# A change to a kernel

A Trainium2 kernel in Tile for eight cores. Each change is traced through the code before it is run; then its result is given, and at the end why.

## The inputs

From the reference program:

~~~python
kernel_name = 'mk_prb_d2_jaxref_r4_4eaf77'
~~~

The reference program's inputs, by name, type and shape, before any split over the cores:

~~~text
L0_attn_x: bfloat16 [8, 512, 256]
L0_attn_W_qkv: bfloat16 [256, 768]
L0_attn_b_qkv: bfloat16 [768]
L0_ffn_centroids: bfloat16 [8, 256]
L0_ffn_ln_g: bfloat16 [8, 256]
L0_ffn_ln_b: bfloat16 [8, 256]
L0_ffn_w1: bfloat16 [8, 1024, 256]
L0_ffn_b1: bfloat16 [8, 1024]
L0_ffn_w2: bfloat16 [8, 256, 1024]
L0_ffn_b2: bfloat16 [8, 256]
L1_attn_Wqkv_w: bfloat16 [768, 256]
L1_attn_Wqkv_b: bfloat16 [768]
L1_attn_conv_w: bfloat16 [256, 256, 3]
L1_attn_conv_b: bfloat16 [256]
L1_attn_out_w: bfloat16 [256, 256]
L1_attn_out_b: bfloat16 [256]
L1_ffn_U1: bfloat16 [256, 64]
L1_ffn_V1: bfloat16 [64, 1024]
L1_ffn_b1: bfloat16 [1024]
L1_ffn_U2: bfloat16 [1024, 64]
L1_ffn_V2: bfloat16 [64, 256]
L1_ffn_b2: bfloat16 [256]
~~~

## The kernel

This version passes the check below. Parts that the changes do not touch are left out, as marked.

~~~python
import struct
from concourse import mybir
import concourse.bass as bass
F32 = mybir.dt.float32
BF = mybir.dt.bfloat16
I32 = mybir.dt.int32
U32 = mybir.dt.uint32
F16 = mybir.dt.float16
AF = mybir.ActivationFunctionType
ALU = mybir.AluOpType
AX = mybir.AxisListType
NEG = -1e30
SHIFT0 = 30.0
CAP = 112
ALL8 = [list(range(8))]
# ... lines 16 to 21 left out
def fill(eng, ap, bits):
    return eng.memset(ap.bitcast(F32), struct.unpack("<f", struct.pack("<HH", bits, bits))[0])
# ... lines 24 to 26 left out
class Plan:
    LAT, TICK, BUSY, FAST, SLOW, SWITCH = 0.24, 3.413, 3060, 0.512e-3, 0.833e-3, 128
    def __init__(self, bufs):
        self.free = dict(P=0.0, V=0.0, A=0.0, G=0.0)
        self.slots = [0.0] * bufs
# ... lines 32 to 37 left out
        self.order = []
    def add(self, name, fn, deps=(), after=(), pe=(), post=(), pool=0, prio=0, lat=0.0, par=None):
        if pe and not isinstance(pe, (list, tuple)):
            pe = [(pe, 1.0, "f")]
        self.items.append((name, fn, tuple(deps), tuple(after), pe, tuple(post), pool, prio, lat, par))
    def start(self, it):
        name, fn, deps, after, pe, post, pool, prio, lat, par = it
        t = 0.0
        for d in deps:
# ... lines 47 to 49 left out
        if pe or not post:
            if par is not None and self.last[0] is not None and self.last[0] != par and pe[0][2] == "r":
                return max(t, self.last[1])
            return max(t, self.free["P"] + (0.0 if not pe or pe[0][2] == self.kind else 0.1))
        return t
    def run(self):
        while self.items:
            best = []
            for i, it in enumerate(self.items):
                if all(d in self.done for d in it[2]) and all(d in self.done for d in it[3]):
                    par = it[9]
                    beside = par is not None and self.last[0] is not None and self.last[0] != par
# ... lines 62 to 65 left out
            name, fn, deps, after, pe, post, pool, prio, lat, par = self.items.pop(i)
            fn()
            self.order.append((name, fn))
            if post and not pe:
                t = max(t, self.free[post[0][0]])
            if pe:
# ... lines 72 to 78 left out
                t = max(t + 0.02, self.free["P"])
                self.free["P"] = t
# ... lines 81 to 87 left out
def kernel(tc, ins, outs):
    nc = tc.nc
    PE, V, A, G = nc.tensor, nc.vector, nc.scalar, nc.gpsimd
# ... lines 91 to 93 left out
    order = tc.manual_schedule(engines={mybir.EngineType.PE, mybir.EngineType.DVE, mybir.EngineType.Activation, mybir.EngineType.Pool})
    order.__enter__()
    def nosync(later, earlier):
        tc.add_manual_dep(
            later.ins, earlier.ins.name,
            mybir.DependencyInfo(mybir.DependencyClass.NoSync, mybir.DependencyReason.DATA),
            reason="order")
    with tc.sbuf_pool(name="cst", bufs=1) as cp, \
# ... lines 102 to 115 left out
        fill(V, rows[:], 0)
# ... lines 117 to 150 left out
        v1 = cp.tile([64, 1024], BF, name="v1")
        nc.sync.dma_start(out=v1[:], in_=ins["L1_ffn_V1"][:, :])
# ... lines 153 to 161 left out
        fill(V, ones[:], B_ONE)
# ... lines 163 to 168 left out
        G.affine_select(out=ident[:], in_=ones[:], pattern=[[1, 128]], compare_op=ALU.is_equal, fill=0.0, base=0, channel_multiplier=-1)
        fill(V, wp0[:, :, :, 16:32], 0)
        fill(V, v32[:, :, :, 16:32], B_ONE)
        desc = cp.tile([128, 4, 8], F32, name="desc")
        G.iota(desc[:], pattern=[[0, 4], [-1, 8]], base=8, channel_multiplier=0, allow_small_or_imprecise_dtypes=True)
        eoff = cp.tile([1, 4, 8], BF, name="eoff")
        G.iota(eoff[:], pattern=[[0, 4], [CAP, 8]], base=0, channel_multiplier=0, allow_small_or_imprecise_dtypes=True)
        earlier = cp.tile([128, 128], BF, name="earlier")
        G.affine_select(out=earlier[:], in_=ones[:], pattern=[[1, 128]], compare_op=ALU.is_gt, fill=0.0, base=0, channel_multiplier=-1)
        slots = cp.tile([128, 8 * CAP], F16, name="slots")
        G.iota(slots[:], pattern=[[1, 8 * CAP]], base=0, channel_multiplier=0, allow_small_or_imprecise_dtypes=True)
        xT = wk.tile([128, 2, 512], BF, name="xT")
        vec = cp.tile([128, NR], F32, name="vec")
        st = wk.tile([128, 4, 6], F32, name="st")
# ... lines 183 to 185 left out
        for hb in range(2):
# ... lines 187 to 196 left out
            for t in (2 * hb, 2 * hb + 1):
                V.bn_stats(out=st[:, t, :], in_=x[:, t, :])
        for t in range(4):
            V.bn_aggr(out=mv[:, t, :], in_=st[:, t, :])
        ve = wk.tile([128, 4], F32, name="ve")
        V.tensor_scalar(out=ve[:], in0=mv[:, :, 1], scalar1=EPS, scalar2=None, op0=ALU.add)
        ve2 = wk.tile([128, 4], F32, name="ve2")
        V.tensor_scalar(out=ve2[:], in0=mv[:, :, 1], scalar1=1.0 + EPS, scalar2=EPS * EPS, op0=ALU.mult, op1=ALU.add)
        rstd = wk.tile([128, 4], F32, name="rstd")
        G.tensor_tensor(out=rstd[:], in0=ve[:], in1=mhalf[:], op=ALU.pow)
        s2 = wk.tile([128, 4], F32, name="s2")
        glast_const = G.tensor_tensor(out=s2[:], in0=ve2[:], in1=mhalf[:], op=ALU.pow)
        for k in range(2):
            G.tensor_copy(wp0[:, k, :, 0:16], w0[:, k, 0:512].rearrange("p (h d) -> p h d", d=16))
# ... lines 211 to 220 left out
        V.tensor_tensor(out=muc[:], in0=bcast(mv[:, :, 0], 8), in1=csum[:].unsqueeze(1).to_broadcast([128, 4, 8]), op=ALU.mult)
        V.tensor_tensor(out=aff[:], in0=pr[:], in1=muc[:], op=ALU.subtract)
        mx = wk.tile([128, 4], F32, name="mx")
        V.tensor_reduce(out=mx[:], in_=aff[:], axis=AX.X, op=ALU.max)
        eq = wk.tile([128, 4, 8], F32, name="eq")
        V.tensor_tensor(out=eq[:], in0=aff[:], in1=bcast(mx[:], 8), op=ALU.is_equal)
        xn = wk.tile([128, 4, 256], BF, name="xn")
        nmr = wk.tile([128, 4], F32, name="nmr")
        V.scalar_tensor_tensor(out=nmr[:], in0=mv[:, :, 0], scalar=-1.0, in1=rstd[:], op0=ALU.mult, op1=ALU.mult)
        for t in range(2):
            A.activation(out=xn[:, t, :], in_=x[:, t, :], func=AF.Identity, bias=nmr[:, t:t + 1], scale=rstd[:, t:t + 1])
        V.tensor_tensor(out=eq[:], in0=eq[:], in1=desc[:], op=ALU.mult)
        cm = wk.tile([128, 4], F32, name="cm")
        V.tensor_reduce(out=cm[:], in_=eq[:], axis=AX.X, op=ALU.max)
        oh = wk.tile([128, 4, 8], BF, name="oh")
        V.tensor_tensor(out=oh[:], in0=desc[:], in1=bcast(cm[:], 8), op=ALU.is_equal)
# ... lines 237 to 253 left out
        V.tensor_scalar(out=hn[:, 0, :], in0=x[:, 0, :], scalar1=mv[:, 0, 0:1], scalar2=s2[:, 0:1], op0=ALU.subtract, op1=ALU.mult)
        pos = wk.tile([128, 4, 8], F32, name="pos")
        V.tensor_tensor(out=pos[:], in0=pc[:], in1=oh[:], op=ALU.mult)
        ixs = wk.tile([128, 4], F32, name="ixs")
        V.tensor_reduce(out=ixs[:], in_=pos[:], axis=AX.X, op=ALU.add)
        S = wk.tile([128, 4, 8, CAP], BF, tag="b1", name="S")
        for t in range(4):
            V.tensor_scalar(out=S[:, t].rearrange("p e c -> p (e c)"), in0=slots[:], scalar1=ixs[:, t:t + 1], scalar2=None, op0=ALU.is_equal)
# ... lines 262 to 265 left out
        A.copy(vec[:], tpv[:])
        qkT = wk.tile([128, 2, 4, 512], BF, tag="b3", name="qkT0")
        qT, kT = qkT[:, 0], qkT[:, 1]
        def proj0(g, ek=V, eq_=A):
            for dst, off, bias, eng in ((kT, 512, R_K0, ek), (qT, 0, R_Q0, eq_)):
# ... lines 271 to 273 left out
                if eng is A:
                    A.activation(out=dst[:, g, :], in_=p[:], func=AF.Identity, bias=vec[:, bias + g:bias + g + 1], scale=1.0)
                else:
                    V.tensor_scalar(out=dst[:, g, :], in0=p[:], scalar1=vec[:, bias + g:bias + g + 1], scalar2=None, op0=ALU.add)
# ... lines 278 to 290 left out
        for k in range(2):
            for eh in range(2):
                p = ps_m.tile([128, 4, CAP], F32, tag="m", name="pd")
                for t in range(4):
                    PE.matmul(p[:], lhsT=hn[:, t, k * 128:(k + 1) * 128], rhs=S[:, t, eh * 4:eh * 4 + 4, :], start=(t == 0), stop=(t == 3))
# ... lines 296 to 299 left out
        with tc.collective(replica_groups=ALL8, shared_outs=[recv[:]], sems=1) as cc:
            inc = cc.remote_dma_broadcast_einops(
                recv.rearrange("p r k c -> p r (k c)"), disp.rearrange("p s k c -> p s (k c)"),
                remote_sem=cc.sems[0], rearrange="R P S F -> S P R F")
            cc.wait_inc(cc.sems[0], inc, acquire=[recv[:]])
        zl = wk.tile([128, 4], F32, name="zl")
        V.tensor_tensor(out=zl[:], in0=mx[:], in1=rstd[:], op=ALU.mult)
        alpha = wk.tile([128, 4], F32, name="alpha")
        A.activation(out=alpha[:], in_=zl[:], func=AF.Tanh, bias=0.0, scale=0.5)
        V.tensor_scalar(out=alpha[:], in0=alpha[:], scalar1=0.5, scalar2=0.5, op0=ALU.mult, op1=ALU.add)
        ixm = wk.tile([128, 4], F32, name="ixm")
        V.tensor_scalar(out=ixm[:], in0=ixs[:], scalar1=float(8 * CAP - 1), scalar2=None, op0=ALU.min)
# ... lines 312 to 315 left out
        w2T = wk.tile([128, 8, 256], BF, name="w2T")
        rx = wk.tile([128, 4, 256], F32, name="rx")
        G.tensor_tensor(out=rx[:], in0=x[:], in1=xn[:], op=ALU.add)
# ... lines 319 to 323 left out
        fill(G, wp1[:, :, :, 16:32], 0)
        cwp = cp.tile([128, 3, 2, 16, 32], BF, name="cwp")
        cwpf = cwp.rearrange("p a k h e -> p a k (h e)")
        fill(G, cwp[:, :, :, :, 16:32], 0)
        v4 = cp.tile([128, 4, 8, 2, 32], BF, name="v4")
        fill(G, v4[:], 0)
        negT = cp.tile([128, 2, 128], BF, name="negT")
        fill(G, negT[:], 0)
        G.affine_select(out=negT[:], in_=negT[:], pattern=[[0, 2], [1, 128]], compare_op=ALU.is_ge, fill=NEG, base=0, channel_multiplier=-1)
        negN = cp.tile([128, 512], BF, name="negN")
        fill(G, negN[:], 0)
        G.affine_select(out=negN[:, 384:512], in_=negN[:, 384:512], pattern=[[-1, 128]], compare_op=ALU.is_ge, fill=NEG, base=0, channel_multiplier=1)
        nident = cp.tile([128, 128], BF, name="nident")
        G.tensor_scalar(out=nident[:], in0=ident[:], scalar1=-1.0, scalar2=None, op0=ALU.mult)
# ... lines 338 to 340 left out
        fill(G, mpb[:], 0)
        hot = cp.tile([128, 4, 32], BF, name="hot")
        G.memset(hot[:], 1.0)
        G.affine_select(out=hot[:], in_=hot[:], pattern=[[1, 4], [-1, 32]], compare_op=ALU.is_equal, fill=0.0, base=0, channel_multiplier=0)
        G.memset(hot[:, 0, 4:32], 1.0)
        spread = cp.tile([128, 2, 4, 2, 16], BF, name="spread")
        idq = ident.rearrange("p (c s) -> p c s", s=32)
        for o in range(2):
            for c in range(0, 4, 2):
                G.tensor_copy(spread[:, o, c:c + 2], idq[:, c ^ 2:(c ^ 2) + 2, 2 * o:2 * o + 2].unsqueeze(3).to_broadcast([128, 2, 2, 16]))
        ctx1 = wk.tile([128, 2, 514], BF, name="ctx1")
        G.memset(ctx1[:, :, 0:1], 0.0)
        G.memset(ctx1[:, :, 513:514], 0.0)
        kz1 = wk.tile([128, 16, 512], BF, name="kz1")
        fill(G, kz1[:], 0)
        obs = cp.tile([128, 256], F32, name="obs")
        G.tensor_tensor(out=obs[:], in0=ob[:], in1=fb2[:], op=ALU.add)
        x1 = wk.tile([128, 4, 256], F32, name="x1")
        rd0 = wk.tile([128, 4, 16], F32, name="rd0")
        rh = wk.tile([128, 2, 8, CAP], BF, name="rh")
        hT = wk.tile([128, 8, 8, CAP], BF, tag="b2", name="hT")
        ysend = wk.tile([CAP, 8, 256], BF, name="ysend")
        yret = nc.dram_tensor("yret", [8 * CAP, 256], BF, kind="Internal")
        yg = [wk.tile([128, 256], BF, name=f"yg{t}") for t in range(4)]
        plan = Plan(6)
        Ps0, o0 = {}, {}
        n0c, fc = [0], [0.0]
        def score0(g, kt, pi):
            n0c[0] += 1
            ss = [ps_m.tile([128, 512], F32, tag="m", name="s0") for _ in range(2)]
            for i, hh in enumerate(PAIRS[pi]):
                PE.matmul(ss[i][:], lhsT=kT[32 * hh:32 * hh + 32, g, kt * 128:(kt + 1) * 128],
                          rhs=qT[32 * hh:32 * hh + 32, g, :], start=True, stop=True)
            P = pp.tile([128, 2, 512], BF, tag="P", bufs=8, name="P0")
            for i in range(2):
                A.activation(out=P[:, i, :], in_=ss[i][:], func=AF.Exp, bias=0.0, scale=1.0)
            Ps0[g, kt, pi] = P
        def value0(g, kt):
            if kt == 0:
                o0[g] = ps_o.tile([128, 512], F32, tag="o", name="o0")
            for hh in range(4):
                PE.matmul(o0[g][32 * hh:32 * hh + 32, :], lhsT=v32[:, kt, 4 * g + hh, :], rhs=Ps0[g, kt, hh % 2][:, hh // 2, :],
                          start=(kt == 0), stop=(kt == 3), skip_group_check=True)
        def norm0(g):
            T = pp.tile([128, 16, 32], F32, tag="T0", bufs=2, name="T0")
            V.transpose(out=T[:], in_=o0[g][:].rearrange("p (j m) -> p m j", m=16))
            V.reciprocal(out=rd0[:, g, :], in_=T[:, :, 16])
            at = pp.tile([128, 256], F32, tag="at", bufs=2, name="at")
            V.tensor_tensor(out=at[:].rearrange("p (m d) -> p m d", d=16), in0=T[:, :, 0:16], in1=bcast(rd0[:, g, :], 16), op=ALU.mult)
            G.tensor_tensor(out=rx[:, g, :], in0=rx[:, g, :], in1=at[:], op=ALU.add)
        def proj0_one(g, isq):
            p = ps_m.tile([128, 512], F32, tag="m", name="pqk")
            dst, off, bias = (qT, 0, R_Q0) if isq else (kT, 512, R_K0)
            for k in range(2):
                PE.matmul(p[:], lhsT=wp0f[:, k, off + g * 128: off + (g + 1) * 128], rhs=xnT[:, k, :], start=(k == 0), stop=(k == 1))
            V.tensor_scalar(out=dst[:, g, :], in0=p[:], scalar1=vec[:, bias + g:bias + g + 1], scalar2=None, op0=ALU.add)
        for t in range(4):
            plan.add(("projv", t), lambda t=t: projv(t), pe=512, post=[("V", 0.45)], pool=1, prio=9)
        for g in (2, 3):
            for q in (0, 1):
                plan.add(("proj0", g, q), lambda g=g, q=q: proj0_one(g, q), pe=1024, post=[("V", 0.6)], pool=1, prio=4)
        prev = None
        for g in range(4):
            for kt in range(4):
                for pi in range(2):
                    plan.add(("s0", g, kt, pi), lambda g=g, kt=kt, pi=pi: score0(g, kt, pi),
                             deps=[("proj0", g, q) for q in (0, 1)] if g >= 2 else [], after=([prev] if prev else []) + ([("v0", (4 * g + kt - 3) // 4, (kt - 3) % 4)] if 4 * g + kt >= 3 else []),
                             pe=[(512, 0.5, "r")], post=[("A", 0.93)], pool=2, prio=lambda: 8 if n0c[0] * 16.0 < 20 * fc[0] + 16 else 3, par=pi)
                    prev = ("s0", g, kt, pi)
                plan.add(("v0", g, kt), lambda g=g, kt=kt: value0(g, kt),
                         deps=[("s0", g, kt, 0), ("s0", g, kt, 1), ("projv", kt)] + ([("n0", g - 2)] if g >= 2 else []),
                         after=[("v0", g, kt - 1)] if kt else ([("v0", g - 1, 3)] if g else []), pe=[(512, 1.0, "c")], prio=8.5)
            plan.add(("n0", g), lambda g=g: norm0(g), deps=[("v0", g, 3)], post=[("V", 1.3), ("G", 0.5)], prio=5)
        def ew1(k):
            tp = ps_m.tile([128, 8, 128], BF, tag="m", name="tw1")
            for f in range(8):
                PE.transpose(tp[:, f, :], w1n[:, f, k * 128:(k + 1) * 128], ident[:])
            V.tensor_copy(w1T[:, k, :], tp[:].rearrange("p f c -> p (f c)"))
        def ew2(h):
            tp = ps_m.tile([128, 4, 2, 128], BF, tag="m", name="tw2")
            for f in range(4):
                for k in range(2):
                    PE.transpose(tp[:, f, k, :], w2n[:, k, (4 * h + f) * 128:(4 * h + f + 1) * 128], ident[:])
            V.tensor_copy(w2T[:, 4 * h:4 * h + 4, :], tp[:].rearrange("p f k c -> p f (k c)"))
        def scale_recv():
            for k in range(2):
                V.tensor_scalar(out=rh[:, k], in0=recv[:, :, k, :], scalar1=vec[:, R_LG + k:R_LG + k + 1], scalar2=vec[:, R_LB + k:R_LB + k + 1], op0=ALU.mult, op1=ALU.add)
        def ffn1(ch, f):
            fc[0] += 0.5
            p = ps_m.tile([128, 4, CAP], F32, tag="m", name="pf1")
            for k in range(2):
                PE.matmul(p[:], lhsT=w1T[:, k, f * 128:(f + 1) * 128], rhs=rh[:, k, ch * 4:ch * 4 + 4, :], start=(k == 0), stop=(k == 1))
            V.tensor_scalar(out=hT[:, f, ch * 4:ch * 4 + 4, :], in0=p[:], scalar1=vec[:, R_B1 + f:R_B1 + f + 1], scalar2=0.0, op0=ALU.add, op1=ALU.max)
        def ffn2(r):
            fc[0] += 1.0
            p = ps_m.tile([CAP, 256], F32, tag="m", name="pf2")
            for f in range(8):
                PE.matmul(p[:], lhsT=hT[:, f, r, :], rhs=w2T[:, f, :], start=(f == 0), stop=(f == 7))
            V.tensor_tensor(out=ysend[:, r, :], in0=p[:], in1=b2e[0:CAP, :], op=ALU.add)
        def send_back():
            yret3 = yret[:, :].rearrange("(r p) d -> p r d", p=CAP)
            with tc.collective(replica_groups=ALL8, shared_outs=[yret3], sems=1) as cc:
                inc = cc.remote_dma_broadcast_einops(
                    yret3, ysend[:], remote_sem=cc.sems[0], rearrange="R P S F -> S P R F")
                cc.wait_inc(cc.sems[0], inc, acquire=[yret3])
        def gather(t):
            G.indirect_dma_start(out=yg[t][:], out_offset=None, in_=yret[:, :], in_offset=bass.IndirectOffsetOnAxis(ap=ixi[t][:], axis=0))
# ... lines 448 to 452 left out
        plan.add("rh", scale_recv, deps=["recv"], post=[("V", 1.2)], prio=7)
        for ch in range(2):
            for f in range(8):
                plan.add(("f1", ch, f), lambda ch=ch, f=f: ffn1(ch, f), deps=["rh", ("ew1", 0), ("ew1", 1)], pe=896, post=[("V", 0.55)], pool=1, prio=7)
            for r in range(4 * ch, 4 * ch + 4):
                plan.add(("f2", r), lambda r=r: ffn2(r), deps=[("f1", ch, f) for f in range(8)] + [("ew2", 0), ("ew2", 1)], pe=2048, post=[("V", 0.35)], pool=1, prio=7)
        plan.add("ret", send_back, deps=[("f2", r) for r in range(8)], post=[("G", 3.0)], prio=8)
        for t in range(4):
            plan.add(("yg", t), lambda t=t: gather(t), deps=["ret"], after=[("yg", t - 1)] if t else [], post=[("G", 1.0)], lat=2.2, prio=8)
# ... lines 462 to 492 left out
        xn1 = wk.tile([128, 4, 256], BF, name="xn1")
        xn1T = wk.tile([128, 2, 512], BF, name="xn1T")
        def l1_stats(t):
            V.scalar_tensor_tensor(out=x1[:, t, :], in0=yg[t][:], scalar=alpha[:, t:t + 1], in1=rx[:, t, :], op0=ALU.mult, op1=ALU.add)
            V.bn_stats(out=st1[:, t, :], in_=x1[:, t, :])
            V.bn_aggr(out=mv1[:, t, :], in_=st1[:, t, :])
        def l1_rstd(hb):
            a, b = 2 * hb, 2 * hb + 2
            V.tensor_scalar(out=ve1[:, a:b], in0=mv1[:, a:b, 1], scalar1=EPS, scalar2=None, op0=ALU.add)
            G.tensor_tensor(out=rs1[:, a:b], in0=ve1[:, a:b], in1=mhalf[:, a:b], op=ALU.pow)
            if hb:
                V.scalar_tensor_tensor(out=nm1[:, a:b], in0=mv1[:, a:b, 0], scalar=-1.0, in1=rs1[:, a:b], op0=ALU.mult, op1=ALU.mult)
        def l1_norm(t):
            if t < 2:
                V.tensor_scalar(out=xn1[:, t, :], in0=x1[:, t, :], scalar1=mv1[:, t, 0:1], scalar2=rs1[:, t:t + 1], op0=ALU.subtract, op1=ALU.mult)
            else:
                A.activation(out=xn1[:, t, :], in_=x1[:, t, :], func=AF.Identity, bias=nm1[:, t:t + 1], scale=rs1[:, t:t + 1])
        def l1_bias(t):
            G.tensor_tensor(out=x1[:, t, :], in0=x1[:, t, :], in1=obs[:], op=ALU.add)
        def l1_trans(hb):
            tp = ps_m.tile([128, 2, 256], BF, tag="m", name="tp1")
            for i in range(2):
                for k in range(2):
                    PE.transpose(tp[:, k, i * 128:(i + 1) * 128], xn1[:, 2 * hb + i, k * 128:(k + 1) * 128], ident[:])
            (V.tensor_copy if hb == 0 else A.copy)(xn1T[:, :, hb * 256:(hb + 1) * 256], tp[:])
        def l1_qk(hb, g):
            hs = slice(hb * 256, (hb + 1) * 256)
            p = ps_m.tile([128, 2, 256], F32, tag="m", name="pqk1")
            for i, off in ((0, 512), (1, 0)):
                for k in range(2):
                    PE.matmul(p[:, i, :], lhsT=wp1f[:, k, off + g * 128:off + (g + 1) * 128], rhs=xn1T[:, k, hs], start=(k == 0), stop=(k == 1))
            V.tensor_scalar(out=k1T[:, g, hs], in0=p[:, 0, :], scalar1=vec[:, R_K1 + g:R_K1 + g + 1], scalar2=None, op0=ALU.add)
            A.activation(out=q1T[:, g, hs], in_=p[:, 1, :], func=AF.Identity, bias=vec[:, R_Q1 + g:R_Q1 + g + 1], scale=1.0)
        def l1_keyz(hb, g):
            hs = slice(hb * 256, (hb + 1) * 256)
            for hh in range(4):
                G.tensor_copy(kz1[32 * hh:32 * hh + 32, 4 * g + hh, hs], k1T[32 * hh:32 * hh + 32, g, hs])
        def l1_v(t):
            p = ps_m.tile([128, 256], F32, tag="m", name="pv1")
            for k in range(2):
                PE.matmul(p[:], lhsT=xn1T[:, k, t * 128:(t + 1) * 128], rhs=wt1[:, k, :], start=(k == 0), stop=False)
            PE.matmul(p[:], lhsT=ones[0:1, :], rhs=bv1[0:1, :], start=False, stop=True)
            for b in range(2):
                A.copy(v4[:, t, :, b, b * 16:b * 16 + 16], p[:].rearrange("p (c b d) -> p c b d", b=2, d=16)[:, :, b, :])
        for t in range(4):
            plan.add(("x1", t), lambda t=t: l1_stats(t), deps=[("yg", t), ("n0", t)], post=[("V", 1.0)], prio=9)
        for hb in range(2):
            ts = (2 * hb, 2 * hb + 1)
            plan.add(("rs", hb), lambda hb=hb: l1_rstd(hb), deps=[("x1", t) for t in ts], post=[("V", 0.1), ("G", 0.6), ("V", 0.07)], prio=9)
            for t in ts:
                plan.add(("xn1", t), lambda t=t: l1_norm(t), deps=[("rs", hb)], post=[("A", 0.5) if hb else ("V", 0.33)], prio=9)
                plan.add(("x1b", t), lambda t=t: l1_bias(t), deps=[("xn1", t)], post=[("G", 0.5)], prio=-1)
            plan.add(("xT1", hb), lambda hb=hb: l1_trans(hb), deps=[("xn1", t) for t in ts], pe=480, post=[("A", 0.48) if hb else ("V", 0.4)], pool=1, prio=9)
            for g in range(4):
                plan.add(("qk1", hb, g), lambda hb=hb, g=g: l1_qk(hb, g), deps=[("xT1", hb), ("tq1", 0), ("tq1", 1)], pe=1024, post=[("V", 0.39), ("A", 0.37)], pool=1, prio=(5.5, 4, 2.5, 2.5)[g] if hb else 9 - g)
# ... lines 548 to 554 stand in the diff
            V.scalar_tensor_tensor(out=ok[:], in0=rd0[:], scalar=1e25, in1=ok[:], op0=ALU.is_le, op1=ALU.mult)
            rank = cp.tile([128, 4], F32, name="rank")
            V.scalar_tensor_tensor(out=rank[:], in0=cm[:], scalar=float(CAP), in1=ixs[:], op0=ALU.mult, op1=ALU.add)
            V.tensor_scalar(out=rank[:], in0=rank[:], scalar1=9.0 * CAP - 0.5, scalar2=None, op0=ALU.is_le)
            V.tensor_tensor(out=ok[:], in0=ok[:], in1=bcast(rank[:], 16), op=ALU.mult)
            okm = cp.tile([128, 1], F32, name="okm")
            V.tensor_reduce(out=okm[:], in_=ok.rearrange("p t h -> p (t h)"), axis=AX.X, op=ALU.min)
            okb = cp.tile([128, 1], BF, name="okb")
# ... lines 563 to 576 stand in the diff
                for h8 in range(8):
                    h = 8 * hh8 + h8
                    g, r = h // 4, slice(32 * (h % 4), 32 * (h % 4) + 32)
                    for t in range(4):
                        s_ = ps_m.tile([128, 512], F32, tag="m", name="ss")
                        PE.matmul(s_[:], lhsT=qT[r, g, t * 128:(t + 1) * 128], rhs=kT[r, g, :], start=True, stop=True)
                        V.tensor_reduce(out=sm[:, 0:1], in_=s_[:], axis=AX.X, op=ALU.max, negate=True)
                        P = pp.tile([128, 2, 512], BF, tag="P", bufs=8, name="Pn")
                        A.activation(out=P[:, 0, :], in_=s_[:], func=AF.Exp, bias=sm[:, 0:1], scale=1.0)
                        tp = ps_m.tile([128, 4, 128], BF, tag="m", name="tps")
                        for kt in range(4):
                            PE.transpose(tp[:, kt, :], P[:, 0, kt * 128:(kt + 1) * 128], ident[:])
                        V.tensor_copy(P[:, 1, :], tp[:].rearrange("p k q -> p (k q)"))
                        o = ps_m.tile([128, 32], F32, tag="m", name="os")
                        for kt in range(4):
                            PE.matmul(o[:], lhsT=P[:, 1, kt * 128:(kt + 1) * 128], rhs=v32[:, kt, h, :], start=(kt == 0), stop=(kt == 3))
                        V.reciprocal(out=sm[:, 1:2], in_=o[:, 16:17])
                        V.tensor_scalar(out=O[:, h8, t, :], in0=o[:, 0:16], scalar1=sm[:, 1:2], scalar2=None, op0=ALU.mult)
                nc.sync.dma_start(out=av[:, 8 * hh8:8 * hh8 + 8], in_=O[:])
            nc.sync.dma_start(out=x1[:], in_=attd[:, :].rearrange("(t p) d -> p t d", p=128))
            V.tensor_tensor(out=rx[:], in0=x[:], in1=xn[:], op=ALU.add)
            V.tensor_tensor(out=rx[:], in0=rx[:], in1=x1[:], op=ALU.add)
            for t in range(4):
                tp = ps_m.tile([128, 2, 128], BF, tag="m", name="tph")
                for k in range(2):
                    PE.transpose(tp[:, k, :], hn[:, t, k * 128:(k + 1) * 128], ident[:])
                V.tensor_copy(xT[:, :, t * 128:(t + 1) * 128], tp[:])
                V.memset(yg[t][:], 0.0)
            V.tensor_copy(ohf32[:], oh[:])
            for e in range(8):
                nc.sync.dma_start(out=w1n[:], in_=ins["L0_ffn_w1"][e].rearrange("(t p) d -> p t d", p=128))
                nc.sync.dma_start(out=w2n[:], in_=ins["L0_ffn_w2"][e].rearrange("(t p) f -> p t f", p=128))
                nc.sync.dma_start(out=b2e[:], in_=ins["L0_ffn_b2"][e].partition_broadcast(128))
                with nc.allow_non_contiguous_dma(reason="vectors of one expert"):
                    nc.sync.dma_start(out=evb[:, 0:2], in_=ins["L0_ffn_ln_g"][e].rearrange("(k p) -> p k", p=128))
                    nc.sync.dma_start(out=evb[:, 2:4], in_=ins["L0_ffn_ln_b"][e].rearrange("(k p) -> p k", p=128))
                    nc.sync.dma_start(out=evb[:, 4:12], in_=ins["L0_ffn_b1"][e].rearrange("(k p) -> p k", p=128))
                V.tensor_copy(evf[:], evb[:])
                for k in range(2):
                    ew1(k)
                    ew2(k)
                    V.tensor_scalar(out=xnT[:, k, :], in0=xT[:, k, :], scalar1=evf[:, k:k + 1], scalar2=evf[:, 2 + k:3 + k], op0=ALU.mult, op1=ALU.add)
                for f in range(8):
# ... lines 620 to 650 stand in the diff
                    segs.append((t, 128 * t, 128 * (t + 1)) if len(ts) > 1 else (t, 0, 128 * (t + 1)))
                ahead[0] += ts != (0,)
                sn = [ps_m.tile([128, 512], F32, tag="m", name="sn") for _ in range(2)]
                for t, c0, n in segs:
                    for i, hh in enumerate(PAIRS[pi]):
                        PE.matmul(sn[i][:, c0:c0 + n], lhsT=qsrc[32 * hh:32 * hh + 32, g, t * 128:(t + 1) * 128],
                                  rhs=k1T[32 * hh:32 * hh + 32, g, 0:n], start=True, stop=True, skip_group_check=True)
                for i, hh in enumerate(PAIRS[pi]):
                    for t, c0, n in segs:
                        V.tensor_tensor_reduce(out=junk[nR[0] % 4][:, 0:n], in0=sn[i][:, c0:c0 + n], in1=negN[:, 512 - n:512], scale=1.0, scalar=-3e38,
                                               op0=ALU.add, op1=ALU.max, accum_out=mpad[:, which, t % 2, g, hh:hh + 1])
                        nR[0] += 1
            def M(g):
                V.tensor_copy(mpb[:, which, :, g, 16::32], mpad[:, which, :, g, :])
            def Q(qb, g):
                p = ps_m.tile([128, 256], F32, tag="m", name="pqa")
                PE.matmul(p[:], lhsT=ident[:], rhs=qsrc[:, g, qb * 256:(qb + 1) * 256], start=True, stop=False, skip_group_check=True)
                for qt in range(2):
                    PE.matmul(p[:, qt * 128:(qt + 1) * 128], lhsT=mpb[:, which, qt, g, :], rhs=nident[:], start=False, stop=True, skip_group_check=True)
                A.copy(qsrc[:, g, qb * 256:(qb + 1) * 256], p[:])
            def segments(qb, blk):
                if qb == 0:
                    return [(0, 0, 0, 256), (1, 256, 128, 128)]
                return [(0, 0, 0, 256), (1, 256, 0, 256)] if blk == 0 else [(2, 0, 0, 256), (3, 256, 128, 128)]
            def S(qb, g, pi, blk):
                segs = segments(qb, blk)
                w = segs[-1][1] + segs[-1][3]
                ahead[0] -= 1
                ss = [ps_m.tile([128, 512], F32, tag="m", name="s1") for _ in range(2)]
                diag = qb == 0 or blk == 1
                for i, hh in enumerate(PAIRS[pi]):
                    if diag:
                        PE.matmul(ss[i].rearrange("p (b c) -> p b c", b=2)[:, :, 0:128], lhsT=ident[:], rhs=negT[:], start=True, stop=False, skip_group_check=True)
                    for kt, c0, q0, n in segs:
                        PE.matmul(ss[i][:, c0:c0 + n], lhsT=kz1[:, 4 * g + hh, kt * 128:(kt + 1) * 128],
                                  rhs=qsrc[:, g, qb * 256 + q0:qb * 256 + q0 + n], start=not diag, stop=True, skip_group_check=True)
                P = pp.tile([128, 2, 512], BF, tag="P", bufs=8, name="P1")
                for i in range(2):
                    A.activation(out=P[:, i, 0:w], in_=ss[i][:, 0:w], func=AF.Exp, bias=0.0, scale=0.25)
                Ps[qb, g, pi, blk] = P
            def N(qb, g, pi, blk):
                if qb not in acc:
                    acc[qb] = (ps_o.tile([128, 2, 256], F32, tag="o", name="num"), ps_o.tile([128, 256], F32, tag="o", name="den"))
                num, den = acc[qb]
                P = Ps[qb, g, pi, blk]
                for kt, c0, q0, n in segments(qb, blk):
                    fin = kt == (1 if qb == 0 else 3)
                    for dn in range(2):
                        for i, hh in enumerate(PAIRS[pi]):
                            h = 4 * g + hh
                            c, o, b = (h % 8) // 2, h // 8, h % 2
                            if dn == 0:
                                PE.matmul(num[32 * c:32 * c + 32, o, q0:q0 + n], lhsT=v4[:, kt, h // 2, b, :], rhs=P[:, i, c0:c0 + n],
                                          start=(kt == 0 and b == 0), stop=(fin and b == 1), skip_group_check=True)
                            else:
                                cd = c ^ 2
                                PE.matmul(den[32 * cd:32 * cd + 32, q0:q0 + n], lhsT=hot[:, 2 * o + b, :], rhs=P[:, i, c0:c0 + n],
                                          start=(kt == 0 and o == 0 and b == 0), stop=(fin and o == 1 and b == 1), skip_group_check=True)
            fin_ = {}
            def Fa(qb):
                num, den = acc[qb]
                denS = pp.tile([128, 256], F32, tag="denS", bufs=1, name="denS")
                A.copy(denS[:], den[:])
                numS = pp.tile([128, 2, 256], F32, tag="numS", bufs=2, name="numS")
                A.copy(numS[:], num[:])
                fin_[qb] = denS, numS
            def Fb(qb):
                rdn = pp.tile([128, 256], BF, tag="rdn", bufs=2, name="rdn")
                V.reciprocal(out=rdn[:], in_=fin_[qb][0][:])
                fin_[qb] += (rdn,)
            def Fc(qb):
                denS, numS, rdn = fin_[qb]
                lo = col0 + 256 * qb
                rb = ps_m.tile([128, 2, 256], F32, tag="m", name="rb")
                for o in range(2):
                    PE.matmul(rb[:, o, :], lhsT=spread[:, o].rearrange("p c b d -> p (c b d)"), rhs=rdn[:], start=True, stop=True)
                V.tensor_tensor(out=ctxT[:, :, lo:lo + 256], in0=numS[:], in1=rb[:], op=ALU.mult)
            lastR = []
            Rs = {(qb, g): [] for qb in range(2) for g in range(4)}
            def add_R(qb, g, pi, ts):
                n = sum(128 * (t + 1) for t in ts)
                plan.add((a, "R", g, pi, ts), lambda g=g, pi=pi, ts=ts: R(g, pi, ts), deps=qdeps(ts, g), after=list(lastR) + ([(a, "M", 0, g)] if qb else []) + ([("xT1", 1)] if a == 0 and g else []),
                         pe=[(n, 0.5, "r")], post=[("V", 2 * (n * 1.04e-3 + 0.07 * len(ts)))], pool=2,
                         prio=4 if ts == (0,) else lambda: 5 if ahead[0] < LEAD else 2, par=pi)
                Rs[qb, g].append((a, "R", g, pi, ts))
                lastR[:] = [(a, "R", g, pi, ts)]
            if a:
                for g in range(4):
                    for pi in (1, 0):
                        add_R(0, g, pi, (0,))
            for qb in range(2):
                for g in range(4):
                    for pi in (1, 0):
                        for ts in ([(1,) if a else (0, 1)] if qb == 0 else [(2,), (3,)]):
# ... lines 745 to 751 stand in the diff
                    for pi in range(2):
                        for blk in range(qb + 1):
                            u = (qb, g, pi, blk)
                            w = 384 if qb == 0 or blk == 1 else 512
                            mk = 512 if qb == 0 or blk == 1 else 0
                            plan.add((a, "S") + u, lambda u=u: S(*u), deps=[(a, "Q", qb, g)] + [("kz", hb, g) for hb in range(qb + 1)], after=lastS + (Ns[-2:-1] if Ns else []),
                                     pe=[(2 * w + mk, 1.0, "f")], post=[("A", 2 * (0.03 + w * 0.87e-3))], pool=2, prio=3)
                            lastS = [(a, "S") + u]
                            us.append((u, w))
                        if len(us) == 2:
                            name = (a, "N") + us[-1][0]
                            plan.add(name, lambda us=us: [N(*u) for u, _ in us],
                                     deps=[(a, "S") + u for u, _ in us] + [("v1", 2 * qb), ("v1", 2 * qb + 1)] + ([(a, "Fa", qb - 1)] if qb else [("n0", 3), (0, "Fa", 1)] if a else [("n0", 3)]),
                                     after=lastN, pe=[(sum(w for _, w in us), 1.0, "c")], prio=4)
                            lastN = [name]
                            Ns.append(name)
                            us = []
                plan.add((a, "Fa", qb), lambda qb=qb: Fa(qb), deps=lastN, post=[("A", 0.8)], prio=7)
                plan.add((a, "Fb", qb), lambda qb=qb: Fb(qb), deps=[(a, "Fa", qb)], post=[("V", 1.67)], prio=4)
                plan.add((a, "Fc", qb), lambda qb=qb: Fc(qb), deps=[(a, "Fb", qb)], pe=512, post=[("V", 0.6)], pool=1, prio=6)
            return lastS
        e1 = attention(0, q1T, 0, ctx1, 1, lambda ts, j: [("qk1", ts[0] // 2, j)], [])
        def conv(g, lo, hi):
            p = ps_m.tile([128, 512], F32, tag="m", name="pcv")
            n = 0
            for tap in range(3):
                for k in range(2):
                    PE.matmul(p[:, lo:hi], lhsT=cwpf[:, tap, k, g * 128:(g + 1) * 128], rhs=ctx1[:, k, lo + tap:hi + tap], start=(n == 0), stop=(n == 5))
                    n += 1
            A.activation(out=q2T[:, g, lo:hi], in_=p[:, lo:hi], func=AF.Identity, bias=vec[:, R_CV + g:R_CV + g + 1], scale=1.0)
        for part, (lo, hi) in enumerate(((0, 255), (255, 512))):
            for g in range(4):
                plan.add(("conv", part, g), lambda g=g, lo=lo, hi=hi: conv(g, lo, hi), deps=[(0, "Fc", part)] + [("tcw", i) for i in range(3)],
                         pe=6 * 257, post=[("A", 0.27)], pool=1, prio=(4.5 if g else 5) if part else 1)
        p1 = wk.tile([64, 512], BF, name="p1")
        gl = wk.tile([128, 8, 512], BF, tag="b1", name="gl")
        q2r = wk.tile([64, 512], BF, name="q2r")
        def lr1():
            p = ps_m.tile([64, 512], F32, tag="m", name="pp1")
            for k in range(2):
                PE.matmul(p[:], lhsT=u1[:, k, :], rhs=xn1T[:, k, :], start=(k == 0), stop=(k == 1))
            A.copy(p1[:], p[:])
        def lr2(f):
            p = ps_m.tile([128, 512], F32, tag="m", name="ph1")
            PE.matmul(p[:], lhsT=v1[:, f * 128:(f + 1) * 128], rhs=p1[:], start=True, stop=True)
            A.activation(out=gl[:, f, :], in_=p[:], func=AF.Gelu_apprx_tanh, bias=vec[:, R_F1 + f:R_F1 + f + 1], scale=1.0)
        def lr3():
            p = ps_m.tile([64, 512], F32, tag="m", name="pq2")
            for f in range(8):
                PE.matmul(p[:], lhsT=u2[:, f, :], rhs=gl[:, f, :], start=(f == 0), stop=(f == 7))
            V.tensor_copy(q2r[:], p[:])
        tiny = cp.tile([128, 1], F32, name="tiny")
        V.memset(tiny[:], 0.0)
        def exp_table():
            A.activation(out=tiny[:], in_=tiny[:], func=AF.Exp, bias=0.0, scale=1.0)
        plan.add("lr1", lr1, deps=[("xT1", 0), ("xT1", 1)], pe=1024, post=[("A", 0.48)], pool=1)
        for f in range(8):
            plan.add(("lr2", f), lambda f=f: lr2(f), deps=["lr1"], after=[(0, "Fa", 1) if f < 3 else (0, "Fc", 1)] + ([("lr2", f - 1)] if f else []), pe=512, post=[("A", 0.6 if f else 1.9)], pool=1, prio=4)
# ... lines 810 to 837 stand in the diff
~~~

## The check

Each version is built for the chip and then run in the instruction-level simulator with its race detector on. The run must end, and the outputs must be finite and agree with the reference within bounds. A version can fail by a data race, a semaphore race, a deadlock, NaN or inf, wrong values, a read of memory that it has not written, or a refusal by the build. The simulator fills memory that was never written with NaN and refuses most reads of bytes that still belong to an earlier tile. Tile gives a tile its slot at its first write; tiles of one tag take their slots in the order in which the code first writes them, while other ready work may be reordered; a deadlock over slots is found when the kernel is built. The race detector takes semaphore waits and drains, with what follows from them, as order. Queue order serves between TensorE's matmuls and transposes, except in the row-tile case below; on another engine it does not order a compute instruction's write after an earlier compute instruction's read, whatever the distance. It also counts as data races, when nothing orders them, two engines on one PSUM bank and 32-partition quadrant, reads included; two matmuls from different row tiles of one tiling mode into one bank and quadrant; and two Pool instructions in which different Q7 cores both read or both write the same 16 partitions, the cores being counted from each operand's start partition. A wait on an engine's compute instruction covers its earlier compute instructions. Most reads of SBUF or PSUM bytes last written under another tensor's name are refused, padding included.

## Change 1, to the kernel above

~~~diff
--- before.py
+++ after.py
@@ -548,7 +548,9 @@
                 plan.add(("kz", hb, g), lambda hb=hb, g=g: l1_keyz(hb, g), deps=[("qk1", hb, g)], post=[("G", 1.3)], prio=4)
             for t in ts:
                 plan.add(("v1", t), lambda t=t: l1_v(t), deps=[("xT1", hb), ("tq1", 0), ("tq1", 1)], pe=768, post=[("A", 0.35)], pool=1, prio=4)
-        flag = cp.tile([1, 1], I32, name="flag")
+        gflag = cp.tile([1, 1], I32, name="gflag")
+        xo = [wk.tile([128, 514 if qb == 0 else 512], BF, name=f"xo{qb}") for qb in range(2)]
+        fill(G, xo[0][:, 512:514], 0)
         def flag0():
             ok = cp.tile([128, 4, 16], F32, name="ok")
             V.tensor_scalar(out=ok[:], in0=rd0[:], scalar1=1e-33, scalar2=None, op0=ALU.is_ge)
@@ -563,14 +565,16 @@
             V.tensor_copy(okb[:], okm[:])
             p = ps_m.tile([1, 1], F32, tag="m", name="pfl")
             PE.matmul(p[:], lhsT=okb[:], rhs=ones[:, 0:1], start=True, stop=True)
-            V.tensor_scalar(out=flag[:], in0=p[:], scalar1=127.5, scalar2=None, op0=ALU.is_lt)
+            V.tensor_scalar(out=xo[0][0:1, 512:513], in0=p[:], scalar1=128.5, scalar2=None, op0=ALU.is_lt)
         attd = nc.dram_tensor("attd", [512, 256], F32, kind="Internal")
         sm = cp.tile([128, 2], F32, name="sm")
         ohf32 = cp.tile([128, 4, 8], F32, name="ohf32")
         evb = cp.tile([128, 12], BF, name="evb")
         evf = cp.tile([128, 12], F32, name="evf")
-        hTs = hT.rearrange("p f r c -> p (f r c)")[:, 0:4096].rearrange("p (f t) -> p f t", f=8)
         def slow0():
+            for g in range(4):
+                proj0_one(g, 0)
+                proj0_one(g, 1)
             av = attd[:, :].rearrange("(h j) (m d) -> (h j m) d", h=16, d=16).rearrange("(h t p) d -> p h t d", h=16, p=128)
             for hh8 in range(2):
                 O = pp.tile([128, 8, 4, 16], F32, tag="numS", bufs=2, name="Os")
@@ -620,31 +624,22 @@
                     p = ps_m.tile([128, 512], F32, tag="m", name="sf1")
                     for k in range(2):
                         PE.matmul(p[:], lhsT=w1T[:, k, f * 128:(f + 1) * 128], rhs=xnT[:, k, :], start=(k == 0), stop=(k == 1))
-                    V.tensor_scalar(out=hTs[:, f, :], in0=p[:], scalar1=evf[:, 4 + f:5 + f], scalar2=0.0, op0=ALU.add, op1=ALU.max)
+                    V.tensor_scalar(out=gl[:, f, :], in0=p[:], scalar1=evf[:, 4 + f:5 + f], scalar2=0.0, op0=ALU.add, op1=ALU.max)
                 for t in range(4):
                     p = ps_m.tile([128, 256], F32, tag="m", name="sf2")
                     for f in range(8):
-                        PE.matmul(p[:], lhsT=hTs[:, f, t * 128:(t + 1) * 128], rhs=w2T[:, f, :], start=(f == 0), stop=(f == 7))
+                        PE.matmul(p[:], lhsT=gl[:, f, t * 128:(t + 1) * 128], rhs=w2T[:, f, :], start=(f == 0), stop=(f == 7))
                     ye = pp.tile([128, 256], F32, tag="at", bufs=2, name="ye")
                     V.tensor_tensor(out=ye[:], in0=p[:], in1=b2e[:], op=ALU.add)
                     V.scalar_tensor_tensor(out=yg[t][:], in0=ye[:], scalar=ohf32[:, t, e:e + 1], in1=yg[t][:], op0=ALU.mult, op1=ALU.add)
-        def check0():
-            reg = nc.values_load(flag[0:1, 0:1], min_val=0, max_val=1)
-            kinds = ("x1", "rs", "xn1", "x1b", "xT1", "qk1", "kz", "v1", "lr1", "R", "M", "Q")
-            again = [fn for name, fn in plan.order if (name[1] if isinstance(name, tuple) and isinstance(name[0], int) else name[0] if isinstance(name, tuple) else name) in kinds]
-            keep = ahead[0]
-            with tc.If(reg > 0):
-                slow0()
-                for fn in again:
-                    fn()
-            ahead[0] = keep
-        plan.add("flag", flag0, deps=[("n0", 3)], post=[("V", 0.6), ("P", 0.1), ("V", 0.1)], pool=1, prio=9)
-        plan.add("check", check0, deps=["flag", ("xT1", 1)], prio=10)
+        plan.add("flag", flag0, deps=[("n0", 3)], after=[(1, "S", 0, 0, 0, 0)], post=[("V", 0.6), ("P", 0.1), ("V", 0.1)], pool=1, prio=0)
         nR = [0]
+        states = []
         ahead = [0]
         LEAD = 5
         def attention(a, qsrc, which, ctxT, col0, qdeps, sdeps):
             acc, Ps = {}, {}
+            states.extend((acc, Ps))
             def R(g, pi, ts):
                 segs = []
                 for t in ts:
@@ -745,7 +740,7 @@
                             add_R(qb, g, pi, ts)
                     plan.add((a, "M", qb, g), lambda g=g: M(g), deps=Rs[qb, g], after=[(a, "Q", qb - 1, g)] if qb else [], post=[("V", 0.08)], prio=6, lat=0.2)
                     plan.add((a, "Q", qb, g), lambda qb=qb, g=g: Q(qb, g), deps=[(a, "M", qb, g)], pe=512, post=[("A", 0.3)], pool=1, prio=6)
-            lastS, lastN, Ns = list(sdeps) + ["check"], [], []
+            lastS, lastN, Ns = list(sdeps), [], []
             for qb in range(2):
                 for g in range(4):
                     us = []
@@ -810,28 +805,39 @@
         plan.add("exp", exp_table, deps=[("lr2", 7)], post=[("A", 1.3)], prio=9)
         plan.add("lr3", lr3, deps=[("lr2", f) for f in range(8)], after=[(1, "S", 0, 1, 0, 0)], pe=4096, post=[("V", 0.55)], pool=1, prio=-1)
         ctx2 = wk.tile([128, 2, 512], BF, name="ctx2")
-        every = [wk.tile([128, 8, 512], BF, tag=f"b{i + 2}", name=f"every{i}") for i in range(2)]
+        every = [wk.tile([128, 8, 512 if i else 514], BF, name=f"every{i}", tag=f"b{i + 2}") for i in range(2)]
         outr = out.rearrange("r (t p) d -> p r t d", p=128)
         attention(1, q2T, 1, ctx2, 0, lambda ts, j: [("conv", 0 if ts == (0,) else 1, j)], ["exp"])
-        xo = [wk.tile([128, 2, 256], BF, name=f"xo{qb}") for qb in range(2)]
         def outp(t):
             p = ps_m.tile([128, 256], F32, tag="m", name="po")
             for k in range(2):
                 PE.matmul(p[:], lhsT=ctx2[:, k, t * 128:(t + 1) * 128], rhs=owt[:, k, :], start=(k == 0), stop=False)
             PE.matmul(p[:], lhsT=q2r[:, t * 128:(t + 1) * 128], rhs=v2[:], start=False, stop=True)
-            V.tensor_tensor(out=xo[t // 2][:, t % 2, :], in0=p[:], in1=x1[:, t, :], op=ALU.add)
+            V.tensor_tensor(out=xo[t // 2][:, t % 2 * 256:t % 2 * 256 + 256], in0=p[:], in1=x1[:, t, :], op=ALU.add)
         def finish(qb):
             ev = every[qb]
             with tc.collective(replica_groups=ALL8, shared_outs=[ev[:]], sems=1) as cc:
-                inc = cc.remote_dma_broadcast_einops(ev[:], xo[qb].rearrange("p a d -> p (a d)"), remote_sem=cc.sems[0], repeat="R p f -> S p R f")
+                inc = cc.remote_dma_broadcast_einops(ev[:], xo[qb][:], remote_sem=cc.sems[0], repeat="R p f -> S p R f")
                 cc.wait_inc(cc.sems[0], inc, acquire=[ev[:]])
-            ev4 = ev.rearrange("p r (t d) -> p r t d", d=256)
+            ev4 = ev[:, :, 0:512].rearrange("p r (t d) -> p r t d", d=256)
             for i in range(2):
                 (nc.sync, nc.scalar)[i if qb else 0].dma_start(out=outr[:, :, 2 * qb + i, :], in_=ev4[:, :, i, :])
         for t in range(4):
             plan.add(("po", t), lambda t=t: outp(t), deps=[(1, "Fc", t // 2), "lr3", "tow", ("x1b", t)], pe=768, post=[("V", 0.35)], pool=1, prio=3)
         for qb in range(2):
-            plan.add(("fin", qb), lambda qb=qb: finish(qb), deps=[("po", 2 * qb), ("po", 2 * qb + 1)], post=[("G", 3.0)], prio=3)
+            plan.add(("fin", qb), lambda qb=qb: finish(qb), deps=[("po", 2 * qb), ("po", 2 * qb + 1)] + ([] if qb else ["flag"]), post=[("G", 3.0)], prio=3)
+        def global_flag():
+            V.tensor_reduce(out=gflag[:], in_=every[0][0:1, :, 512], axis=AX.X, op=ALU.max)
+        plan.add("gflag", global_flag, deps=[("fin", 0)], post=[("V", 0.1)], prio=3)
         plan.run()
+        reg = nc.values_load(gflag[0:1, 0:1], min_val=0, max_val=1)
+        kinds = ("x1", "rs", "xn1", "x1b", "xT1", "qk1", "kz", "v1", "lr1", "lr2", "exp", "lr3", "conv", "R", "M", "Q", "S", "N", "Fa", "Fb", "Fc", "po", "fin")
+        with tc.If(reg > 0):
+            slow0()
+            for st in states:
+                st.clear()
+            for name, fn in plan.order:
+                if (name[1] if isinstance(name, tuple) and isinstance(name[0], int) else name[0] if isinstance(name, tuple) else name) in kinds:
+                    fn()
     order.__exit__(None, None, None)
     lp.__exit__(None, None, None)
~~~

### Trace

1. Hunks, in order.
   - `flag` (1x1 I32) becomes `gflag`. The `xo` tiles move up, `xo[0]` growing to 514 columns, and `fill(G, xo[0][:, 512:514], 0)` is added.
   - `flag0` now writes `xo[0][0:1, 512:513]` with threshold 128.5 in place of 127.5.
   - `hTs`, the view of `hT` (tag b2), goes. `slow0` gains eight `proj0_one` calls that write `qT` and `kT`.
   - The slow expert FFN uses `gl` (tag b1) instead of `hTs`.
   - `check0` goes. "flag" moves after `(1, "S", 0, 0, 0, 0)` with prio 0. `states` collects `acc` and `Ps`.
   - The "check" dependency leaves `lastS`.
   - `every[0]` becomes 8x514 and keeps tag b2; `every[1]` keeps b3. `finish` sends all of `xo[qb]`. "gflag" reduces column 512.
   - After `plan.run()`, the register load and the `If` run `slow0` and replay more kinds, "fin" among them.

2. The new flag column. `xo[0]` has rows of 514 * 2 = 1028 bytes and column 512 starts at byte 1024. The F32 bitcast of two bf16 elements is one aligned word, so the fill is legal on Pool. `flag0` then writes partition 0, column 512, from PSUM on VectorE with an SBUF bf16 output, and 0 or 1 is exact there. The fill covers the other 127 partitions and column 513, so the broadcast reads no unwritten bytes: `outp(0)` and `outp(1)` write columns 0:256 and 256:512.

3. The order of flag and broadcast. `("fin", 0)` depends on "flag", `("po", 0)` and `("po", 1)`, so all bytes of `xo[0]` have their writers before the send. `global_flag` reads `every[0][0:1, :, 512]`, which is 8 values in one partition, after the `acquire=[ev[:]]` wait. The output is one I32 element, written before `nc.values_load(gflag[0:1, 0:1], ...)`. That closes the flag's dataflow.

4. The threshold. `okb` holds at most 1 in each of 128 partitions, so the matmul gives at most 128. `128 < 128.5` always holds, and each core sends 1. The `If` body therefore runs on every core, and the slow path must itself be right. Since it recomputes the whole tail, the version still aims at the right result.

5. Python state in the replay. `for st in states: st.clear()` rebinds `st`, but the `bn_stats` calls on the old `st` were issued long before, and `l1_stats` uses `st1`. Clearing `acc` makes `N` allocate new `num` and `den`; clearing `Ps` is followed by new `S` calls. `fin_[qb]` is reassigned by `Fa`. `plan.order` is complete by then and `fn()` does not extend it.

6. Replay coverage. `q1T` is rewritten by "qk1" and `q2T` by "conv", so the in-place subtraction in `Q` does not accumulate. `x1` serves as scratch in `slow0` and is rebuilt by "x1". `ctx1` columns are rewritten by "Fc". "lr2" rebuilds `gl` after the slow FFN used it. Nothing stale shows in these.

7. Tags touched by `slow0`. Is each tagged tile that it uses still the owner of its slot?
   - b1: `S`, then `gl`. `S` has no accessor in `slow0` or in the replayed kinds. `gl` is the later tile and stays alive, so its use is safe.
   - b2: `hT`, then `every[0]`. `hTs` is gone, and "f1" and "f2" are not in `kinds`, so `hT` has no access after `fin(0)`.
   - b3: `qkT0`, declared `tag="b3", name="qkT0"`, with `qT, kT = qkT[:, 0], qkT[:, 1]`; then `every[1]`, whose tag is `f"b{i + 2}"` with i = 1, which is b3. This pair needs a trace.

8. Accesses of b3 in code order.
   - First: the early projections and `proj0_one` write `qkT0`, and `score0` reads it.
   - Middle: `finish(1)` in `plan.run()` makes the first write of `every[1]` through the broadcast, followed by two output DMAs. The slot is needed here.
   - Last: inside the `If`, `proj0_one(0, 0)` through `proj0_one(3, 1)` write `kT` and `qT` again; 16 heads x 4 query tiles read them as `lhsT=qT[r, g, ...]` and `rhs=kT[r, g, :]`. After that the replayed `finish(1)` writes `every[1]` again.
   The new projections are the same handles as before, not a new tile.

9. Can the slot pass from `qkT0` to `every[1]` at the middle point? A tile's release depends on all of its accessors, and those now include `slow0`'s matmuls inside the `If`. Before the change the last `slow0` access came in `check0`, which preceded every `S` of attention and so `fin(1)`. Now `fin(1)` is issued first. The first write of `every[1]` waits for the release of `qkT0`; that release waits for instructions in an `If` that comes after `fin(1)` under the manual order for PE, DVE, Activation and Pool. Neither can go first.

10. Could a second slot break the cycle? The `wk` pool's line is among those left out, so its count is not visible. The printed design argues for one: the removed `hTs` and the eight added projections make sense only if `every` overwrites those bytes. With one slot, recomputing values does not hand the slot back, because `qkT0` is still the earlier tile with later accessors. Even a takeover for the `If` would need `every[1]` to return to b3 in the replay, an alternation that one allocation per tile cannot express.

11. Remaining places, briefly. `every[0]` at 8 * 514 * 2 = 8224 bytes fits beside `hT` at 14336 in b2. `xo[0]` grows by 4 bytes. Collectives inside the `If` are new, and whether the builder accepts them is not visible. The output is written twice, by the first `finish` and by the replay, on tiles and DRAM that Tile tracks.

12. Weighing. The b3 cycle is independent of run-time values and of timing, and a slot deadlock is found when the kernel is built, before any race or value can show. The forecast is a deadlock over b3, between `every[1]` and the late uses of `qkT0`. The residual doubt is the unseen slot count and how the builder treats a late access.

Verdict before the run: it deadlocks (chance of passing: 8 in 100).

### Result

The version deadlocked.

~~~text
concourse.bass_interp.DeadlockException: Deadlock detected!
Tile every1_437 (needed by I-2715, InstRemoteDMABroadcastHostgenTriggerAnt from kernel.py::819) is waiting for a slot of tag 'b3' of pool 'wk' (bufs=1); all of that tag's slots are held by qkT0_293.
If the tiles on a line above must be live at the same time, raise bufs= for their tag or give some of them another tag.
Core 0, ins I-2716, InstRegisterAlu from kernel.py::819 deadlocked waiting for instruction I-2715, InstRemoteDMABroadcastHostgenTriggerAnt from kernel.py::819 to start in instruction I-2716
Core 0, ins I-2717, InstRemoteDMABroadcastHostgenTriggerAnt from kernel.py::820 deadlocked waiting for instruction I-2715, InstRemoteDMABroadcastHostgenTriggerAnt from kernel.py::819 to complete in instruction I-2717
Core 0, ins I-2717, InstRemoteDMABroadcastHostgenTriggerAnt from kernel.py::820 deadlocked waiting for instruction I-2716, InstRegisterAlu from kernel.py::819 to start in instruction I-2717
Core 0, ins I-2718, InstRemoteWaitInc from kernel.py::821 deadlocked waiting for instruction I-2717, InstRemoteDMABroadcastHostgenTriggerAnt from kernel.py::820 to complete in instruction I-2718
Core 0, ins I-2718, InstRemoteWaitInc from kernel.py::821 deadlocked waiting for instruction I-2715, InstRemoteDMABroadcastHostgenTriggerAnt from kernel.py::819 to start in instruction I-2718
Core 0, ins I-2719, InstDMACopy from kernel.py::824 deadlocked waiting for instruction I-2718, InstRemoteWaitInc from kernel.py::821 to complete in instruction I-2719
Core 0, ins I-2720, InstDMACopy from kernel.py::824 deadlocked waiting for instruction I-2718, InstRemoteWaitInc from kernel.py::821 to complete in instruction I-2720
Core 0, ins I-2722, InstTensorLoad from kernel.py::833 deadlocked waiting for instruction I-2718, InstRemoteWaitInc from kernel.py::821 to start in instruction I-2722
[cut]
~~~

## Trying a fix

Step 9 found it: every1_437 (I-2715) waits for tag 'b3', pool 'wk', bufs=1, held by qkT0_293. The slow arm's queries and keys need storage outside b3; `gl` has the same 4096 bf16 columns, owns b1 last, and stays idle until the slow FFN.

~~~diff
--- before.py
+++ after.py
@@ -573,4 +573,6 @@
         evf = cp.tile([128, 12], F32, name="evf")
         def slow0():
+            nonlocal qT, kT
+            qT, kT = gl[:, 0:4], gl[:, 4:8]
             for g in range(4):
                 proj0_one(g, 0)
~~~

The rebinding redirects `proj0_one` and the slow score matmuls to `gl`, so `qkT0` has its last access before `finish(1)` and b3 can pass on. The FFN overwrites `gl` only after those reads, and Tile orders that; no space is added. The always-taken arm and its replayed collectives have not run before, so a race, a builder refusal or another late slot may still be hidden. Slightly better than even. Chance of passing: 57 in 100.

The patched version passed the check.

The run confirms that placing the slow arm's projections in `gl` cures the fault for the check, and that the always-taken arm and its replayed collectives pass with it. It does not time anything, and the patched version was not run on a chip. No part of the change is given up. The try's "need storage outside b3" is too strict: what they need is storage outside `qkT0`. `every[1]`, which holds the b3 slot by then and has the same size, is a candidate too.

## Why change 1 failed

A tile is released only after all its accessors, those inside a later `If` included, and a later tile of a one-slot tag takes its slot at its first write. The rule comes from Tile's slot allocation.

In the earlier kernel `check0` ran `slow0`, and "check" stood in `lastS`, ahead of the S steps of the attention. The last use of `qT` and `kT` therefore preceded `finish(1)`.

On a chip. The build stops while the instructions are being ordered, so no program exists and nothing reaches a chip.

The trace in hindsight. The forecast was right, and steps 8 and 9 decided it. Step 10's "recomputing values does not hand the slot back" holds for values that are written into `qkT0` again; the patched version writes them into `gl`, which step 7 had already found alive and safe to use, so nothing has to be handed back. The recounts hold: 8224 bytes for `every[0]`, 14336 for `hT`, 1028 for a row of `xo[0]`. Step 11's "fits beside" is loose, since `every[0]` takes a slot of the same tag after `hT` and does not lie beside it.

Step 10 inferred one slot from the printed design, and the message confirms it. Step 12's doubt about a late access is settled for this build: it keeps the slot held. Step 11's doubt is settled as well: the builder accepts the collectives inside the `If`. Step 4's always-true flag, `128 < 128.5`, is untouched by the patch, so the patched version takes the slow path in every run.

To carry over. When a change moves a recovery path to the end of a kernel, list every tile that the path touches with its tag and slot count, and check that no later tile of that tag, first written before the moved code, needs the slot of a tile that the moved code still uses.
